# A change to a kernel

A Trainium2 kernel in raw Bass. Each change is traced through the code before it is run; then its result is given, and at the end why.

## The inputs

From the reference program:

~~~python
kernel_name = 'mk_conv_seq_d2_conv_nchw256_492b0d'
~~~

The reference program's inputs, by name, type and shape:

~~~text
x: float32 [16, 256, 32, 32]
L0_conv_w_qkv: float32 [768, 256]
L0_conv_w_proj: float32 [256, 256]
L0_conv_b_proj: float32 [256]
L0_conv_g1: float32 [256]
L0_conv_beta1: float32 [256]
L0_conv_g2: float32 [256]
L0_conv_beta2: float32 [256]
L0_conv_w1: float32 [1024, 256]
L0_conv_b1: float32 [1024]
L0_conv_w2: float32 [256, 1024]
L0_conv_b2: float32 [256]
L1_conv_wf: float32 [32, 256]
L1_conv_bf: float32 [32]
L1_conv_wg: float32 [32, 256]
L1_conv_bg: float32 [32]
L1_conv_wh: float32 [32, 256]
L1_conv_bh: float32 [32]
L1_conv_wv: float32 [256, 32]
L1_conv_bv: float32 [256]
L1_conv_gamma: float32 [1]
~~~

## The kernel

This version passes the check below. Parts that the changes do not touch are left out, as marked.

~~~python
from contextlib import ExitStack
import concourse.bass as bass
from concourse import mybir
F32 = mybir.dt.float32
F32R = mybir.dt.float32r
ALU = mybir.AluOpType
ACT = mybir.ActivationFunctionType
AX = mybir.AxisListType
P = 128
DH = 32
HI, LO = 0, 1
NEG = 3 * DH
CH = 512
EPS = 1e-5
DMA = 16
V_G1, V_BETA1, V_G2, V_BETA2, V_BPROJ, V_B1, V_B2, V_BV, V_BF, V_BG, V_BH, V_GAMMA, V_COLS = (
    0, 2, 4, 6, 8, 10, 18, 20, 22, 23, 24, 25, 26)
B_QK, B_V, B_PROJ, B_FFN, B_OUT, B_COLS = 0, 4, 6, 8, 16, 18
def attention_layers(nc, x, wqkv, wproj, w1, w2, wfgh, wv, vecs, out):
    IMGS, C, N = x.shape
    CT = C // P
    KT = N // P
    NCH = N // CH
    HEADS = C // DH
    G = P // DH
    GROUPS = HEADS // G
    HID = w1.shape[1]
    HT = HID // P
    SCALE = float(DH) ** -0.5
    assert (CT, KT, NCH, G, GROUPS, HT) == (2, 8, 2, 4, 2, 8)
def split_evenly(n, parts, i):
    return range(n * i // parts, n * (i + 1) // parts)
class Plan:
    def __init__(self, before, jobs, segments, places, more=True):
        self.jobs, self.segments, self.places, self.more = jobs, segments, places, more
        self.uses = [use for part in segments.values() for use in part]
# ... lines 37 to 39 left out
def attention_layers(nc, x, wqkv, wproj, w1, w2, wfgh, wv, vecs, out):
    IMGS, C, N = x.shape
    CT = C // P
    KT = N // P
    NCH = N // CH
    HEADS = C // DH
    G = P // DH
    GROUPS = HEADS // G
    HID = w1.shape[1]
    HT = HID // P
    SCALE = float(DH) ** -0.5
    assert (CT, KT, NCH, G, GROUPS, HT) == (2, 8, 2, 4, 2, 8)
    STEPS = NCH * KT
    L0_HALVES = GROUPS * STEPS * 2
    HALVES = L0_HALVES + KT
    PV = GROUPS * STEPS + KT
# ... lines 56 to 86 stand in the diff
                  "qk": [(name, n) for name in ("q0", "k0") for n in range(NCH)],
                  "maxima": maxima(0, range(ITEMS)) + [("turn", 0)]}, [0])
    LOOP = Plan(FIRST, LOOP_JOBS, loop_segments(True), [1, 0, 2])
    LAST = Plan(FIRST, [j for j in LOOP_JOBS if j not in NEXT], loop_segments(False), [1, 2], more=False)
    def job_done(pl, it, name):
        return pl.jobs_before + it * NJ + pl.jobs.index(name) + 1
    def uses_up_to(pl, it, use):
        return pl.uses_before + it * len(LOOP.uses) + pl.uses.index(use) + 1
# ... lines 95 to 98 left out
    with ExitStack() as ctx:
        def sb(name, shape, dt=F32):
            return ctx.enter_context(nc.sbuf_tensor(name, shape, dt))
        def sem(name):
            return ctx.enter_context(nc.semaphore(name))
        wqkv_s = sb("wqkv_s", [P, 2, CT, 3 * C], F32R)
        wproj_s = sb("wproj_s", [P, 2, CT, C], F32R)
# ... lines 106 to 110 left out
        vec = sb("vec", [P, V_COLS])
        bias = sb("bias", [P, B_COLS])
        avg = sb("avg", [P, P])
# ... lines 114 to 116 left out
        xin = sb("xin", [P, CT, N])
        y = sb("y", [P, CT, N])
        xc = sb("xc", [P, CT, N])
        sq = sb("sq", [P, CT, N])
# ... lines 121 to 125 left out
        vals1 = sb("vals1", [P, KT, DH])
        pr = sb("pr", [P, 4, 2, CH])
# ... lines 128 to 130 left out
        hid_hi = ks[:, G:2 * G, :].rearrange("p a (b c) -> p (a b) c", c=CH)
        hid_lo = qs[:, G:2 * G, :].rearrange("p a (b c) -> p (a b) c", c=CH)
        q0_stage, k0_stage = xc[:, :, :].bitcast(F32R), y[:, :, :].bitcast(F32R)
        stage1 = act[:, :, :, :].rearrange("p a t n -> p (a t) n")
        f_stack, g_stack = qs[:, G, :], ks[:, G, :]
# ... lines 136 to 141 stand in the diff
        att_o, att_d = lin[:, 2, 0, :], lin[:, 2, 1, :]
        vec_loaded = sem("vec_loaded")
        weights_loaded = sem("weights_loaded")
        consts_zeroed = sem("consts_zeroed")
# ... lines 146 to 150 left out
        x_next_loaded = sem("x_next_loaded")
        x_loaded = sem("x_loaded")
# ... lines 153 to 158 left out
        norm_split = [sem(f"norm_split{k}") for k in range(2)]
        job_ready = sem("job_ready")
        ring_ready = sem("ring_ready")
        ring_read = sem("ring_read")
        qk0_hi = sem("qk0_hi")
# ... lines 164 to 169 left out
        scores_ready = sem("scores_ready")
        exp_done = sem("exp_done")
        pv_done = sem("pv_done")
        vals_ready = sem("vals_ready")
# ... lines 174 to 184 stand in the diff
        hid_split = sem("hid_split")
        y2_ready = sem("y2_ready")
        y2_hi = sem("y2_hi")
        y2_split = sem("y2_split")
        fg_hi = sem("fg_hi")
        fg_stacked = sem("fg_stacked")
        x0_recip = sem("x0_recip")
        x0_ready = sem("x0_ready")
        x0_hi = sem("x0_hi")
        x0_split = sem("x0_split")
        out_ready = sem("out_ready")
# ... lines 196 to 202 stand in the diff
            READ[f"up{i // 4}_{i % 4}"] = (hid_ready, 2 * i + 2, 16)
        READ["q1"], READ["k1"] = (qk1_staged, 1, 2), (qk1_staged, 2, 2)
        READ["f"], READ["g"], READ["h"] = (fg_stacked, 1, 2), (fg_stacked, 2, 2), (vals1_ready, 1, 1)
        def wait_read(eng, pl, it, name):
            signal, value, per_image = READ[name]
# ... lines 208 to 220 stand in the diff
        raw_w1 = xc[:, :, :]
        prf = pr[:, :, :, :].rearrange("p a b c -> p (a b c)")
        raw_w2 = prf[:, 0:HT * C].rearrange("p (t c) -> p t c", c=C)
        raw_proj = prf[:, 2048:2048 + CT * C].rearrange("p (t c) -> p t c", c=C)
# ... lines 225 to 229 left out
        def _(sp):
# ... lines 231 to 249 left out
            def stack1(pl, it, heads):
                sp.wait_ge(qk1_staged, image_next(pl, it) * 2 + 2)
                stack(1, [stage1[:, i, :].bitcast(F32) for i in range(4)], heads)
            def place_negm(pl, it, grp):
                n = ITEMS if grp < 2 else KT
                sp.wait_ge(ring_read, uses_up_to(pl, it, ("turn", grp)))
                row = qs[NEG:NEG + 1, G * grp:G * grp + G, :] if grp < 2 else qs[NEG:NEG + 1, G:G + 1, :]
# ... lines 257 to 272 stand in the diff
                             ).then_inc(ones_ready, DMA)
                place_negm(pl, it, 2)
                if pl.more:
                    stack1(pl, it, range(1, G))
                for t in range(CT):
                    if t == CT - 1 and pl.more:
                        sp.wait_ge(job_ready, job_done(pl, it, f"out{t}"))
                        stack1(pl, it, [0])
                    sp.wait_ge(out_ready, it * CT + t + 1)
# ... lines 282 to 295 stand in the diff
            sp.wait_ge(y_free, 1 + IMGS * CT * DMA)
        @block.gpsimd
        def _(pool):
            nc.gpsimd.memset(avg[:, :], 1.0 / C).then_inc(consts_ready, 1)
# ... lines 300 to 309 left out
        def _(pe):
# ... lines 311 to 332 left out
            def triple(dst, w, cols, src, tok, tiles):
                n_mm = 0
                for t in tiles:
                    for a, b in ((HI, HI), (LO, HI), (HI, LO)):
                        last = pe.matmul(dst, w[:, a, t, cols], src[:, b, t, tok],
                                         start=n_mm == 0, stop=n_mm == 3 * len(tiles) - 1)
                        n_mm += 1
                return last
# ... lines 341 to 354 left out
            def values(half):
                for i in range(4):
                    last = keys_first(pair(f"vals{half}")[:, i // 2, (i % 2) * C:(i % 2) * C + C], nrm, 4 * half + i,
                                      wqkv_s[:, :, :, 2 * C:3 * C])
                last.then_inc(job_ready, 1)
            def ring(pl, it, segment, part=0, parts=1):
                uses = pl.segments[segment]
                for use in [uses[i] for i in split_evenly(len(uses), parts, part)]:
# ... lines 363 to 370 left out
                    if kind == "max":
# ... lines 372 to 379 left out
                        last = pe.matmul(bank, q[:, t * P:t * P + P], k[:, columns(n)], start=True, stop=True)
                    elif kind == "turn":
                        n = ITEMS if use[1] < 2 else KT
                        pe.wait_ge(max_ready, place_no(pl, it, use[1]))
                        last = pe.transpose(bank[0:n, 0:P], mxc[:, 0:n], ident[:, :])
                    elif kind == "mean":
                        _, k, n = use
# ... lines 387 to 400 stand in the diff
                        last = triple(bank, wqkv_s, slice(first, first + P), nrm, columns(use[1]), range(CT))
                    last.then_inc(ring_ready, 1)
            def half_scores(it, idx, cols):
                if idx >= 2:
                    pe.wait_ge(exp_done, it * HALVES + idx - 1)
                for i, (k, kt, q, n) in enumerate(cols):
                    last = pe.matmul(lin[:, idx % 2, i, :], k[0:NEG + 1, kt * P:kt * P + P],
# ... lines 408 to 413 left out
            def step_pv(it, g, s, between=lambda: None):
# ... lines 415 to 417 left out
                if kt == 0 and g + n > 0:
                    pe.wait_ge(den_copied, it * 4 + 2 * g + n)
                    pe.wait_ge(num_copied, it * 4 + 2 * g + n)
                for j in range(G):
                    pe.matmul(att_o[j * DH:j * DH + DH, :], vals[:, kt, (G * g + j) * DH:(G * g + j + 1) * DH],
                              pr[:, (idx + j // 2) % 4, j % 2, :], start=kt == 0, stop=kt == KT - 1)
                between()
                for j in range(G):
# ... lines 426 to 435 stand in the diff
                    last = triple(pair(name)[:, i, :], w1_s, slice(m * P, m * P + P), act, columns(n), range(CT))
                last.then_inc(job_ready, 1)
            def hidden_down(it, n):
                name = f"down{n}"
                for k in range(HT):
                    if k % 2 == 0:
                        pe.wait_ge(hid_split, it * 2 * 4 + n * 4 + k // 2 + 1)
                    for m in range(CT):
                        for i, (a, b) in enumerate(((HI, hid_hi), (LO, hid_hi), (HI, hid_lo))):
                            last = pe.matmul(pair(name)[:, m, :], w2_s[:, a, k, m * P:m * P + P], b[:, k, :],
                                             start=k == 0 and i == 0, stop=k == HT - 1 and i == 2)
                last.then_inc(job_ready, 1)
            def image(pl, it):
                pe.wait_ge(negm_placed, (pl.places_before + it * len(LOOP.places)) * DMA)
                pe.wait_ge(vals_ready, it * 2 + 2)
                for g in range(GROUPS):
                    if g == 1:
                        pe.wait_ge(negm_placed, place_no(pl, it, 1) * DMA)
                    for s in range(STEPS):
                        def beside(part):
                            ring(pl, it, g * STEPS + s, part, 4)
                        for p in range(2):
                            step_scores(it, g, s, p)
                            beside(p)
                        if s > 0:
                            step_pv(it, g, s - 1, lambda: beside(2))
                        else:
# ... lines 463 to 509 stand in the diff
                pe.wait_ge(negm_placed, place_no(pl, it, 2) * DMA)
                for kt in range(KT + 1):
                    if kt < KT:
                        half_scores(it, L0_HALVES + kt, [(g_stack, kt, f_stack, n) for n in range(NCH)])
# ... lines 514 to 525 left out
                for m in range(CT):
                    for n in range(NCH):
                        last = pe.matmul(pair(f"out{m}")[:, n, :], wv_s[:, m * P:m * P + P],
                                         x0s[:, columns(n)], start=True, stop=True)
                    last.then_inc(job_ready, 1)
                wait_read(pe, pl, it, "out1")
            pe.wait_ge(ones_ready, 1)
# ... lines 533 to 540 stand in the diff
            wait_read(pe, FIRST, 0, "k1")
            with pe.Fori(0, IMGS - 1) as it:
                image(LOOP, it)
            image(LAST, IMGS - 1)
        @block.scalar
        def _(sc):
# ... lines 547 to 549 left out
            def norm_square(pl, it, k, n):
                image = image_next(pl, it) if k == 0 else it
                sc.wait_ge(ring_read, uses_up_to(pl, it, ("mean", k, n)))
                nc.scalar.activation(sq[:, :, temps(k, n)], xc[:, :, columns(n)], ACT.Square).then_inc(squared[k], 1)
            def norm_guess(pl, it, k, n):
                image = image_next(pl, it) if k == 0 else it
                var, guess = sq[:, 0, temps(k, n)], sq[:, 1, temps(k, n)]
                sc.wait_ge(ring_read, uses_up_to(pl, it, ("var", k, n)))
                nc.scalar.activation(guess, var, ACT.Ln).then_inc(log_ready[k], 1)
                sc.wait_ge(log_ready[k], image * NCH + n + 1)
                nc.scalar.activation(guess, guess, ACT.Exp, scale=-0.5).then_inc(guess_ready[k], 1)
            def norm_hi(pl, it, k, n):
                image = image_next(pl, it) if k == 0 else it
# ... lines 563 to 575 stand in the diff
                nc.scalar.activation(stage1[:, slot, :], pair(name), ACT.Identity,
                                     bias=bias[:, col:col + 1]).then_inc(qk1_hi, 1)
            def vals_evac(pl, it, half):
                sc.wait_ge(job_ready, job_done(pl, it, f"vals{half}"))
                nc.scalar.copy(vals[:, 4 * half:4 * half + 4, :], pair(f"vals{half}")).then_inc(vals_ready, 1)
            def half_exp(it, idx, scale):
                sc.wait_ge(scores_ready, it * HALVES + idx + 1)
                if 4 <= idx < L0_HALVES:
                    sc.wait_ge(pv_done, it * PV + (idx - 4) // 2 + 1)
                elif idx >= L0_HALVES + 4:
                    sc.wait_ge(pv_done, it * PV + GROUPS * STEPS + idx - 4 - L0_HALVES + 1)
                nc.scalar.activation(pr[:, idx % 4, :, :], lin[:, idx % 2, :, :], ACT.Exp,
                                     scale=scale).then_inc(exp_done, 1)
            def den_copy(it, g, n):
                sc.wait_ge(pv_done, it * PV + (g * NCH + n + 1) * KT)
# ... lines 591 to 596 stand in the diff
                        wait_stacked(sc, it, 1, j)
                sc.wait_ge(quot_ready, it * 4 + 2 * g + n + 1)
                nc.scalar.copy(act[:, HI, g, columns(n)], quot).then_inc(quot_hi, 1)
# ... lines 600 to 663 stand in the diff
                    sc.wait_ge(job_ready, job_done(pl, it, name))
                    nc.scalar.activation(dst[0:3 * DH], pair(name)[0:3 * DH], ACT.Identity,
                                         bias=vec[0:3 * DH, V_BF + i:V_BF + i + 1]).then_inc(fg_hi, 1)
                sc.wait_ge(job_ready, job_done(pl, it, "h"))
# ... lines 668 to 674 left out
                sc.wait_ge(x0_ready, it * NCH + NCH)
                for r in (0, 2):
                    nc.scalar.copy(x0s[r * DH:r * DH + DH, :], x0).then_inc(x0_hi, 1)
            for n in range(NCH):
# ... lines 679 to 686 stand in the diff
            qk1_evac(FIRST, 0, "k1")
            with sc.Fori(0, IMGS - 1) as it:
                image(LOOP, it)
            image(LAST, IMGS - 1)
        @block.vector
        def _(ve):
            V = nc.vector
# ... lines 694 to 727 left out
            def ring(pl, it, segment):
                for use in pl.segments[segment]:
# ... lines 730 to 741 left out
                    elif kind == "turn":
                        n = ITEMS if use[1] < 2 else KT
                        ve.wait_ge(ring_ready, no)
                        if pl is not FIRST:
                            ve.wait_ge(negm_placed, (place_no(pl, it, use[1]) - 1) * DMA)
                        V.tensor_scalar(negm[0:n, :], bank[0:n, 0:P], -1.0, None, ALU.mult).then_inc(ring_read, 1)
                    elif kind == "mean":
# ... lines 749 to 759 stand in the diff
                        ve.wait_ge(qk0_hi, image_next(pl, it) * 4 + (0 if kind == "q0" else 2) + n + 1)
                        V.scalar_tensor_tensor(out=dst[:, 1, columns(n)], in0=bank, scalar=bias[:, col:col + 1],
                                               in1=dst[:, 0, columns(n)].bitcast(F32),
                                               op0=ALU.add, op1=ALU.subtract).then_inc(ring_read, 1)
            def norm_scale(pl, it, k, n):
                image = image_next(pl, it) if k == 0 else it
                a, r = sq[:, 0, temps(k, n)], sq[:, 1, temps(k, n)]
                base = (image * NCH + n) * 3
                ve.wait_ge(guess_ready[k], image * NCH + n + 1)
                V.scalar_tensor_tensor(out=a, in0=a, scalar=-0.5, in1=r, op0=ALU.mult, op1=ALU.mult).then_inc(newton[k], 1)
                ve.wait_ge(newton[k], base + 1)
                V.tensor_tensor(a, a, r, ALU.mult).then_inc(newton[k], 1)
                ve.wait_ge(newton[k], base + 2)
                V.scalar_tensor_tensor(out=a, in0=a, scalar=1.5, in1=r, op0=ALU.add, op1=ALU.mult).then_inc(newton[k], 1)
                ve.wait_ge(newton[k], base + 3)
                for t in range(CT):
                    last = V.tensor_tensor(xc[:, t, columns(n)], xc[:, t, columns(n)], a, ALU.mult)
                last.then_inc(normed[k], 1)
            def norm_lo(pl, it, k, n):
                image = image_next(pl, it) if k == 0 else it
                dst = nrm if k == 0 else act
                ve.wait_ge(normed_hi[k], image * NCH + n + 1)
                V.tensor_tensor(dst[:, LO, :, columns(n)], xc[:, :, columns(n)], dst[:, HI, :, columns(n)].bitcast(F32),
                                ALU.subtract).then_inc(norm_split[k], 1)
            def qk1_lo(pl, it, name):
                i, slot, col = (0, 0, B_QK + 1) if name == "q1" else (1, 2, B_QK + 3)
                ve.wait_ge(qk1_hi, image_next(pl, it) * 2 + i + 1)
                V.scalar_tensor_tensor(out=stage1[:, slot + 1, :], in0=pair(name).rearrange("p a b -> p (a b)"),
                                       scalar=bias[:, col:col + 1], in1=stage1[:, slot, :].bitcast(F32),
                                       op0=ALU.add, op1=ALU.subtract).then_inc(qk1_staged, 1)
            def num_copy(it, g, n):
                ve.wait_ge(pv_done, it * PV + (g * NCH + n + 1) * KT)
# ... lines 792 to 868 stand in the diff
                    rows = slice(row * DH, row * DH + DH)
# ... lines 870 to 878 stand in the diff
                V.reciprocal(sq[0:2 * DH, 0, 0:CH], att_o[2 * DH:4 * DH, :]).then_inc(x0_recip, 1)
                ve.wait_ge(x0_recip, it + 1)
                for n in range(NCH):
# ... lines 882 to 891 left out
            def y2_split_lo(it, n):
                ve.wait_ge(y2_hi, it * NCH + n + 1)
                V.tensor_tensor(act[:, LO, :, columns(n)], y[:, :, columns(n)], act[:, HI, :, columns(n)].bitcast(F32),
                                ALU.subtract).then_inc(y2_split, 1)
# ... lines 896 to 910 left out
def kernel(**inputs):
# ... lines 912 to 917 left out
    def columns(v):
        v = np.tile(v, P // v.size) if v.size < P else v
        return v.reshape(-1, P).T
# ... lines 921 to 935 left out
    args = [nc.dram_tensor(k, v.shape, F32, kind="ExternalInput").ap() for k, v in arrays.items()]
    args.append(nc.dram_tensor("out_y", (imgs, c, hh * ww), F32, kind="ExternalOutput").ap())
# ... lines 938 to 940 left out
~~~

## The check

Each version is built for the chip and then run in the instruction-level simulator with its race detector on. The run must end, and the outputs must be finite and agree with the reference within bounds. A version can fail by a data race, a semaphore race, a deadlock, NaN or inf, wrong values, a read of memory that it has not written, or a refusal by the build. The simulator fills memory that was never written with NaN and refuses most reads of bytes that still belong to an earlier tile. The race detector takes semaphore waits and drains, with what follows from them, as order. Queue order serves between TensorE's matmuls and transposes, except in the row-tile case below; on another engine it does not order a compute instruction's write after an earlier compute instruction's read, whatever the distance. It also counts as data races, when nothing orders them, two engines on one PSUM bank and 32-partition quadrant, reads included; two matmuls from different row tiles of one tiling mode into one bank and quadrant; and two Pool instructions in which different Q7 cores both read or both write the same 16 partitions, the cores being counted from each operand's start partition. A wait on an engine's compute instruction covers its earlier compute instructions. Most reads of SBUF or PSUM bytes last written under another tensor's name are refused, padding included.

## Change 1, to the kernel above

~~~diff
--- before.py
+++ after.py
@@ -56,31 +56,37 @@
     ITEMS = G * KT
     STACK = 6 * DMA
     NEXT = ("vals0", "vals1", "q1", "k1")
-    LOOP_JOBS = (["proj0", "vals0", "vals1", "proj1"] + [f"up0_{j}" for j in range(4)] + ["down0"]
+    LOOP_JOBS = (["up0_0", "up0_1", "vals0", "up0_2", "up0_3", "vals1", "down0"]
                  + [f"up1_{j}" for j in range(4)] + ["down1", "f", "g", "h", "q1", "k1", "out0", "out1"])
     PAIR = {name: i % 3 for i, name in enumerate(LOOP_JOBS)}
+    PAIR["out0"], PAIR["out1"] = 1, 2
     NJ = len(LOOP_JOBS)
-    assert NJ % 3 == 0
     def maxima(grp, items):
         return [("max", grp, it, n) for it in items for n in range(NCH)]
     HEAD_ORDER = [1, 2, 3, 0]
-    in_order = [j * KT + t for j in HEAD_ORDER for t in range(KT)]
+    SPREAD = {1: (6, 6, 4, 6, 1, 2, 6, 1, 3, 5, 6, 6, 3, 4, 5, 0), 0: (0, 0, 3, 5, 6, 6, 6, 6, 5, 3, 6, 4, 4, 5, 1, 4)}
+    assert all(sum(counts) == ITEMS * NCH for counts in SPREAD.values())
     def loop_segments(more):
+        maxima1 = maxima(1, [j * KT + t for j in HEAD_ORDER for t in range(KT)])
+        maxima0 = maxima(0, range(ITEMS))
         segments = {}
-        over = STEPS - 2
         for s in range(STEPS):
-            uses = maxima(1, [in_order[i] for i in split_evenly(ITEMS, over, s)]) if s < over else []
-            if s == over:
-                uses.append(("turn", 1))
+            segments[s] = [maxima1.pop(0) for _ in range(SPREAD[1][s])]
+            if s == STEPS - 1:
+                segments[s].append(("turn", 1))
             if more:
-                uses += {4: [("mean", 0, 0)], 5: [("var", 0, 0)], 7: [("mean", 0, 1)], 8: [("var", 0, 1)],
-                         12: [("q0", n) for n in range(NCH)], 13: [("k0", n) for n in range(NCH)]}.get(s, [])
-            segments[s] = uses
+                segments[s] += {2: [("mean", 0, 0)], 3: [("var", 0, 0)], 5: [("mean", 0, 1)], 6: [("var", 0, 1)],
+                                8: [("q0", 0)], 9: [("q0", 1)], 12: [("k0", 0)], 13: [("k0", 1)]}.get(s, [])
         for s in range(STEPS):
-            segments[STEPS + s] = maxima(0, split_evenly(ITEMS, over, s - 2)) if more and s >= 2 else []
-        segments["mean2"] = [("mean", 1, 0)]
-        segments["norm2"] = ([("turn", 0)] if more else []) + [("var", 1, 0), ("mean", 1, 1), ("var", 1, 1)]
-        segments["layer1"] = maxima(2, range(KT)) + [("turn", 2)]
+            segments[STEPS + s] = [maxima0.pop(0) for _ in range(SPREAD[0][s])] if more else []
+            segments[STEPS + s] += {11: [("proj", 0, m) for m in range(CT)], 12: [("mean", 1, 0)],
+                                    13: [("var", 1, 0)]}.get(s, [])
+        segments["turn"] = [("turn", 0)] if more else []
+        segments["proj"] = [("proj", 1, m) for m in range(CT)]
+        segments["mean2"] = [("mean", 1, 1)]
+        segments["var2"] = [("var", 1, 1)]
+        segments["layer1"] = maxima(2, range(KT))
+        segments["turn1"] = [("turn", 2)]
         return segments
     FIRST = Plan(None, list(NEXT),
                  {"mean": [("mean", 0, 0)], "mean, var": [("var", 0, 0), ("mean", 0, 1)], "var": [("var", 0, 1)],
@@ -136,6 +142,7 @@
         x0s = qs[0:3 * DH, G, :]
         den = sq[:, 0, 0:CH]
         quot = sq[:, 1, 0:CH]
+        guess = sq[:, 0, CH:2 * CH]
         x0 = sq[0:DH, 1, :]
         maxp = ctx.enter_context(nc.psum_tensor("maxp", [P, 2, CH], F32))
         lin = ctx.enter_context(nc.psum_tensor("lin", [P, 3, 2, CH], F32))
@@ -174,11 +181,12 @@
         vals1_ready = sem("vals1_ready")
         den_copied = sem("den_copied")
         num_copied = sem("num_copied")
-        recip_ready = sem("recip_ready")
+        den_log = sem("den_log")
+        den_guess = sem("den_guess")
+        recip_step = sem("recip_step")
         quot_ready = sem("quot_ready")
         quot_hi = sem("quot_hi")
         heads_ready = sem("heads_ready")
-        y_ready = sem("y_ready")
         y_free = sem("y_free")
         hid_ready = sem("hid_ready")
         hid_hi_ready = sem("hid_hi_ready")
@@ -196,7 +204,6 @@
         READ = {}
         for w in range(2):
             READ[f"vals{w}"] = (vals_ready, w + 1, 2)
-            READ[f"proj{w}"] = (y_ready, w + 1, NCH)
             READ[f"down{w}"] = (y2_ready, CT * (w + 1), NCH * CT)
             READ[f"out{w}"] = (out_ready, w + 1, CT)
         for i in range(8):
@@ -208,13 +215,16 @@
             eng.wait_ge(signal, (image_next(pl, it) if name in NEXT else it) * per_image + value)
         def wait_pair(eng, pl, it, name):
             before = [j for j in pl.jobs[:pl.jobs.index(name)] if PAIR[j] == PAIR[name]]
-            wait_read(eng, pl, it, before[-1])
+            if before:
+                wait_read(eng, pl, it, before[-1])
         def wait_stacked(eng, image, grp, head):
             eng.wait_ge(head_stacked[grp][head], (image + 1) * STACK)
         def pair(name):
             return lin[:, PAIR[name], :, :]
         def columns(n):
             return slice(n * CH, n * CH + CH)
+        def norm_source(k):
+            return xc if k == 0 else y
         def temps(k, n):
             return columns(1 if k == 0 else 1 - n)
         raw_qkv = y[:, :, 0:3 * C]
@@ -257,16 +267,14 @@
                 sp.dma_start(row.bitcast(F32).rearrange("p a (b c) -> p (a b) c", c=P),
                              negm[0:n, :].bitcast(F32)).then_inc(negm_placed, DMA)
             def image(pl, it):
-                if pl.more:
-                    following = x[bass.ds(it + 1, 1), :, :].rearrange("a (t p) n -> p (a t) n", p=P)
-                    sp.wait_ge(y_free, it * CT * DMA + 1)
-                    sp.dma_start(y[:, :, :], following).then_inc(x_next_loaded, DMA)
                 place_negm(pl, it, 1)
                 if pl.more:
                     sp.wait_ge(num_copied, it * 4 + 2)
                     stack0()
                     place_negm(pl, it, 0)
-                    sp.wait_ge(y_ready, it * NCH + NCH)
+                    following = x[bass.ds(it + 1, 1), :, :].rearrange("a (t p) n -> p (a t) n", p=P)
+                    sp.wait_ge(norm_split[1], it * NCH + NCH)
+                    sp.dma_start(xc[:, :, :], following).then_inc(x_next_loaded, DMA)
                     sp.dma_start(xin[:, :, :], following).then_inc(x_loaded, DMA)
                 sp.wait_ge(job_ready, job_done(pl, it, "down1"))
                 sp.dma_start(ks[NEG:NEG + 1, G:2 * G, :].bitcast(F32), ks[NEG:NEG + 1, 0:G, :].bitcast(F32)
@@ -282,14 +290,12 @@
                     sp.dma_start(out[bass.ds(it, 1), t * P:t * P + P, :].rearrange("a p n -> p (a n)"),
                                  y[:, t, :]).then_inc(y_free, DMA)
             sp.wait_ge(weights_ready, 1)
-            for dst, signal in ((y, x_next_loaded), (xin, x_loaded)):
+            for dst, signal in ((xc, x_next_loaded), (xin, x_loaded)):
                 sp.dma_start(dst[:, :, :], x[0, :, :].rearrange("(t p) n -> p t n", p=P)).then_inc(signal, DMA)
             sp.wait_ge(ring_read, uses_up_to(FIRST, 0, ("k0", NCH - 1)))
             stack0()
             stack1(FIRST, 0, HEAD_ORDER)
             place_negm(FIRST, 0, 0)
-            for j in range(G):
-                wait_stacked(sp, 0, 0, j)
             with sp.Fori(0, IMGS - 1) as it:
                 image(LOOP, it)
             image(LAST, IMGS - 1)
@@ -387,14 +393,20 @@
                         if k == 0:
                             pe.wait_ge(x_next_loaded, image * DMA + DMA)
                         else:
-                            pe.wait_ge(y_ready, it * NCH + n + 1)
+                            pe.wait_ge(ring_read, uses_up_to(pl, it, ("proj", n, CT - 1)))
                         for t in range(CT):
-                            last = pe.matmul(bank, avg[:, :], y[:, t, columns(n)], start=t == 0, stop=t == CT - 1)
+                            last = pe.matmul(bank, avg[:, :], norm_source(k)[:, t, columns(n)],
+                                             start=t == 0, stop=t == CT - 1)
                     elif kind == "var":
                         _, k, n = use
                         pe.wait_ge(squared[k], (image if k == 0 else it) * NCH + n + 1)
                         for t in range(CT):
                             last = pe.matmul(bank, avg[:, :], sq[:, t, temps(k, n)], start=t == 0, stop=t == CT - 1)
+                    elif kind == "proj":
+                        _, n, m = use
+                        if m == 0:
+                            pe.wait_ge(heads_ready, it * 4 + 3 + n)
+                        last = triple(bank, wproj_s, slice(m * P, m * P + P), act, columns(n), range(CT))
                     else:
                         first = 0 if kind == "q0" else C
                         pe.wait_ge(norm_split[0], image * NCH + use[1] + 1)
@@ -426,10 +438,6 @@
                     last = pe.matmul(att_d[j * DH:j * DH + DH, :], ones[:, :],
                                      pr[:, (idx + j // 2) % 4, j % 2, :], start=kt == 0, stop=kt == KT - 1)
                 last.then_inc(pv_done, 1)
-            def token_chunk(name, w, src, n):
-                for m in range(CT):
-                    last = triple(pair(name)[:, m, :], w, slice(m * P, m * P + P), src, columns(n), range(CT))
-                last.then_inc(job_ready, 1)
             def hidden_up(name, n, j):
                 for i in range(2):
                     m = 2 * j + i
@@ -463,47 +471,57 @@
                             beside(2)
                         beside(3)
                     step_pv(it, g, STEPS - 1)
-                pe.wait_ge(heads_ready, it * 4 + 3)
+                def up(n, j):
+                    if (n, j) not in ((0, 0), (0, 1)):
+                        wait_pair(pe, pl, it, f"up{n}_{j}")
+                    hidden_up(f"up{n}_{j}", n, j)
                 pe.wait_ge(exp_done, it * HALVES + L0_HALVES)
-                token_chunk("proj0", wproj_s, act, 0)
-                if pl.more:
-                    values(0)
-                ring(pl, it, "mean2")
+                pe.wait_ge(norm_split[1], it * NCH + 1)
+                up(0, 0)
+                up(0, 1)
+                ring(pl, it, "turn")
                 pe.wait_ge(den_copied, it * 4 + 4)
                 pe.wait_ge(num_copied, it * 4 + 4)
                 if pl.more:
+                    values(0)
+                up(0, 2)
+                ring(pl, it, "proj")
+                up(0, 3)
+                ring(pl, it, "mean2")
+                if pl.more:
+                    wait_pair(pe, pl, it, "vals1")
                     values(1)
-                pe.wait_ge(heads_ready, it * 4 + 4)
-                wait_read(pe, pl, it, "proj0")
-                token_chunk("proj1", wproj_s, act, 1)
-                ring(pl, it, "norm2")
-                for n in range(NCH):
-                    pe.wait_ge(norm_split[1], it * NCH + n + 1)
-                    for j in range(4):
-                        name = f"up{n}_{j}"
-                        if pl.more or (n, j) not in ((0, 0), (0, 1)):
-                            wait_pair(pe, pl, it, name)
-                        hidden_up(name, n, j)
-                    wait_pair(pe, pl, it, f"down{n}")
-                    hidden_down(it, n)
+                ring(pl, it, "var2")
+                wait_pair(pe, pl, it, "down0")
+                hidden_down(it, 0)
+                pe.wait_ge(norm_split[1], it * NCH + NCH)
+                for j in range(4):
+                    up(1, j)
+                wait_pair(pe, pl, it, "down1")
+                hidden_down(it, 1)
                 wait_pair(pe, pl, it, "f")
                 wait_pair(pe, pl, it, "g")
                 for n in range(NCH):
                     pe.wait_ge(y2_split, it * NCH + n + 1)
                     projection("f", wfg_s, slice(0, 3 * DH), act, [n])
                     projection("g", wfg_s, slice(3 * DH, 6 * DH), act, [n])
+                pe.wait_ge(fg_stacked, it * 2 + 2)
+                ring(pl, it, "layer1", 0, 4)
                 wait_pair(pe, pl, it, "h")
                 for k in range(KT):
                     last = keys_first(pair("h")[:, 0, k * DH:k * DH + DH], act, k, wh_s)
                 last.then_inc(job_ready, 1)
+                ring(pl, it, "layer1", 1, 4)
                 if pl.more:
                     wait_pair(pe, pl, it, "q1")
                     projection("q1", wqkv_s, slice(P, C), nrm)
-                pe.wait_ge(fg_stacked, it * 2 + 2)
-                ring(pl, it, "layer1")
+                ring(pl, it, "layer1", 2, 4)
                 if pl.more:
                     wait_pair(pe, pl, it, "k1")
                     projection("k1", wqkv_s, slice(C + P, 2 * C), nrm)
+                ring(pl, it, "layer1", 3, 4)
+                ring(pl, it, "turn1")
+                if pl.more:
                     wait_read(pe, pl, it, "k1")
                 wait_read(pe, pl, it, "h")
                 pe.wait_ge(ones_ready, 1 + (it + 1) * DMA)
@@ -533,8 +551,8 @@
             for segment in ("mean", "mean, var", "var", "qk"):
                 ring(FIRST, 0, segment)
             values(0)
+            wait_pair(pe, FIRST, 0, "vals1")
             values(1)
-            wait_pair(pe, FIRST, 0, "q1")
             projection("q1", wqkv_s, slice(P, C), nrm)
             projection("k1", wqkv_s, slice(C + P, 2 * C), nrm)
             ring(FIRST, 0, "maxima")
@@ -563,13 +581,14 @@
                 dst = nrm if k == 0 else act
                 sc.wait_ge(normed[k], image * NCH + n + 1)
                 nc.scalar.copy(dst[:, HI, :, columns(n)], xc[:, :, columns(n)]).then_inc(normed_hi[k], 1)
-            def qk0_evac(pl, it, name):
+            def qk0_evac(pl, it, name, n):
                 dst, col = (q0_stage, B_QK) if name == "q0" else (k0_stage, B_QK + 2)
-                for n in range(NCH):
-                    use = (name, n)
-                    sc.wait_ge(ring_ready, uses_up_to(pl, it, use))
-                    nc.scalar.activation(dst[:, 0, columns(n)], maxp[:, pl.uses.index(use) % 2, :], ACT.Identity,
-                                         bias=bias[:, col:col + 1]).then_inc(qk0_hi, 1)
+                use = (name, n)
+                if name == "k0" and pl is not FIRST:
+                    sc.wait_ge(y_free, it * CT * DMA + 1)
+                sc.wait_ge(ring_ready, uses_up_to(pl, it, use))
+                nc.scalar.activation(dst[:, 0, columns(n)], maxp[:, pl.uses.index(use) % 2, :], ACT.Identity,
+                                     bias=bias[:, col:col + 1]).then_inc(qk0_hi, 1)
             def qk1_evac(pl, it, name):
                 slot, col = (0, B_QK + 1) if name == "q1" else (2, B_QK + 3)
                 sc.wait_ge(job_ready, job_done(pl, it, name))
@@ -591,6 +610,12 @@
                 if g + n > 0:
                     sc.wait_ge(quot_ready, it * 4 + 2 * g + n)
                 nc.scalar.copy(den, att_d).then_inc(den_copied, 1)
+            def den_recip(it, g, n):
+                k = it * 4 + 2 * g + n
+                sc.wait_ge(den_copied, k + 1)
+                nc.scalar.activation(guess, den, ACT.Ln).then_inc(den_log, 1)
+                sc.wait_ge(den_log, k + 1)
+                nc.scalar.activation(guess, guess, ACT.Exp, scale=-1.0).then_inc(den_guess, 1)
             def quot_split(it, g, n):
                 if g + n == 0:
                     for j in range(G):
@@ -600,64 +625,72 @@
             def y2_split_hi(it, n):
                 sc.wait_ge(y2_ready, it * 2 * CT + CT * (n + 1))
                 nc.scalar.copy(act[:, HI, :, columns(n)], y[:, :, columns(n)]).then_inc(y2_hi, 1)
-            def beside(pl, it, s):
-                if s == 4:
-                    norm_square(pl, it, 0, 0)
-                elif s == 5:
-                    norm_guess(pl, it, 0, 0)
-                elif s == 6:
-                    norm_hi(pl, it, 0, 0)
-                elif s == 7:
-                    norm_square(pl, it, 0, 1)
-                elif s == 8:
-                    norm_guess(pl, it, 0, 1)
-                elif s == 9:
-                    norm_hi(pl, it, 0, 1)
-                elif s == 12:
-                    qk0_evac(pl, it, "q0")
-                elif s == 13:
-                    qk0_evac(pl, it, "k0")
+            def beside(pl, it, s, at):
+                when = (s, at)
+                if pl.more:
+                    for n in range(NCH):
+                        if when == (3 + 3 * n, 1):
+                            norm_square(pl, it, 0, n)
+                        elif when == (4 + 3 * n, 1):
+                            norm_guess(pl, it, 0, n)
+                        elif when == (5 + 3 * n, 1):
+                            norm_hi(pl, it, 0, n)
+                        elif when == (9 + n, 0):
+                            qk0_evac(pl, it, "q0", n)
+                        elif when == (13 + n, 0):
+                            qk0_evac(pl, it, "k0", n)
+                for (g, n), copy_at, guess_at, split_at in (((0, 0), KT, KT + 3, KT + 5),
+                                                            ((0, 1), STEPS, STEPS + 1, STEPS + 3),
+                                                            ((1, 0), STEPS + KT, STEPS + KT + 1, STEPS + KT + 2)):
+                    if when == (copy_at, 2):
+                        den_copy(it, g, n)
+                    elif when == (guess_at, 1):
+                        den_recip(it, g, n)
+                    elif when == (split_at, 1):
+                        quot_split(it, g, n)
+                if when == (STEPS + 13, 1):
+                    norm_square(pl, it, 1, 0)
+                elif when == (STEPS + 14, 1):
+                    norm_guess(pl, it, 1, 0)
+                elif when == (STEPS + 15, 1):
+                    norm_hi(pl, it, 1, 0)
+            def hidden(pl, it, i):
+                n, j = i // 4, i % 4
+                hid32 = pr[:, j, :, :]
+                sc.wait_ge(job_ready, job_done(pl, it, f"up{n}_{j}"))
+                if i >= 4:
+                    sc.wait_ge(hid_split, it * 8 + i - 3)
+                for e in range(2):
+                    nc.scalar.activation(hid32[:, e, :], pair(f"up{n}_{j}")[:, e, :],
+                                         ACT.Relu, bias=bias[:, B_FFN + 2 * j + e:B_FFN + 2 * j + e + 1]
+                                         ).then_inc(hid_ready, 1)
+                sc.wait_ge(hid_ready, it * 16 + 2 * i + 2)
+                if i == 4:
+                    sc.wait_ge(job_ready, job_done(pl, it, "down0"))
+                nc.scalar.copy(hid_hi[:, 2 * j:2 * j + 2, :], hid32).then_inc(hid_hi_ready, 1)
             def image(pl, it):
-                for g in range(GROUPS):
-                    for s in range(STEPS):
-                        for p in range(2):
-                            half_exp(it, (g * STEPS + s) * 2 + p, SCALE)
-                        if g == 0 and pl.more:
-                            beside(pl, it, s)
-                        if s == 0 and g > 0:
-                            den_copy(it, g - 1, 1)
-                        if s == 6 and g > 0:
-                            quot_split(it, g - 1, 1)
-                        if s == KT:
-                            den_copy(it, g, 0)
-                        if s == STEPS - 2:
-                            quot_split(it, g, 0)
+                for s in range(GROUPS * STEPS):
+                    beside(pl, it, s, 0)
+                    half_exp(it, 2 * s, SCALE)
+                    beside(pl, it, s, 1)
+                    half_exp(it, 2 * s + 1, SCALE)
+                    beside(pl, it, s, 2)
                 den_copy(it, 1, 1)
+                den_recip(it, 1, 1)
+                hidden(pl, it, 0)
+                quot_split(it, 1, 1)
+                hidden(pl, it, 1)
                 if pl.more:
                     vals_evac(pl, it, 0)
-                norm_square(pl, it, 1, 0)
+                hidden(pl, it, 2)
+                hidden(pl, it, 3)
+                norm_square(pl, it, 1, 1)
                 if pl.more:
                     vals_evac(pl, it, 1)
-                quot_split(it, 1, 1)
-                norm_guess(pl, it, 1, 0)
-                norm_square(pl, it, 1, 1)
-                norm_hi(pl, it, 1, 0)
                 norm_guess(pl, it, 1, 1)
                 norm_hi(pl, it, 1, 1)
-                for i in range(NCH * 4):
-                    n, j = i // 4, i % 4
-                    hid32 = pr[:, j, :, :]
-                    sc.wait_ge(job_ready, job_done(pl, it, f"up{n}_{j}"))
-                    if i >= 4:
-                        sc.wait_ge(hid_split, it * 8 + i - 3)
-                    for e in range(2):
-                        nc.scalar.activation(hid32[:, e, :], pair(f"up{n}_{j}")[:, e, :],
-                                             ACT.Relu, bias=bias[:, B_FFN + 2 * j + e:B_FFN + 2 * j + e + 1]
-                                             ).then_inc(hid_ready, 1)
-                    sc.wait_ge(hid_ready, it * 16 + 2 * i + 2)
-                    if i == 4:
-                        sc.wait_ge(job_ready, job_done(pl, it, "down0"))
-                    nc.scalar.copy(hid_hi[:, 2 * j:2 * j + 2, :], hid32).then_inc(hid_hi_ready, 1)
+                for i in range(4, 8):
+                    hidden(pl, it, i)
                 y2_split_hi(it, 0)
                 y2_split_hi(it, 1)
                 for i, (name, dst) in enumerate((("f", f_stack), ("g", g_stack))):
@@ -679,8 +712,9 @@
                 norm_square(FIRST, 0, 0, n)
                 norm_guess(FIRST, 0, 0, n)
                 norm_hi(FIRST, 0, 0, n)
-            qk0_evac(FIRST, 0, "q0")
-            qk0_evac(FIRST, 0, "k0")
+            for name in ("q0", "k0"):
+                for n in range(NCH):
+                    qk0_evac(FIRST, 0, name, n)
             vals_evac(FIRST, 0, 0)
             vals_evac(FIRST, 0, 1)
             qk1_evac(FIRST, 0, "q1")
@@ -749,11 +783,24 @@
                         n = use[2]
                         ve.wait_ge(ring_ready, no)
                         for t in range(CT):
-                            last = V.tensor_tensor(xc[:, t, columns(n)], y[:, t, columns(n)], bank, ALU.subtract)
+                            last = V.tensor_tensor(xc[:, t, columns(n)], norm_source(use[1])[:, t, columns(n)], bank,
+                                                   ALU.subtract)
                         last.then_inc(ring_read, 1)
                     elif kind == "var":
                         ve.wait_ge(ring_ready, no)
                         V.tensor_scalar(sq[:, 0, temps(*use[1:])], bank, EPS, None, ALU.add).then_inc(ring_read, 1)
+                    elif kind == "proj":
+                        _, n, m = use
+                        if n == 0 and m == 0:
+                            if pl.more:
+                                for j in range(G):
+                                    wait_stacked(ve, it + 1, 0, j)
+                            ve.wait_ge(y_free, it * CT * DMA + 1)
+                            ve.wait_ge(x_loaded, it * DMA + DMA)
+                        ve.wait_ge(ring_ready, no)
+                        V.scalar_tensor_tensor(out=y[:, m, columns(n)], in0=bank,
+                                               scalar=bias[:, B_PROJ + m:B_PROJ + m + 1], in1=xin[:, m, columns(n)],
+                                               op0=ALU.add, op1=ALU.add).then_inc(ring_read, 1)
                     else:
                         n = use[1]
                         dst, col = (q0_stage, B_QK) if kind == "q0" else (k0_stage, B_QK + 2)
@@ -792,77 +839,73 @@
                 if g + n > 0:
                     ve.wait_ge(heads_ready, it * 4 + 2 * g + n)
                 V.tensor_copy(quot, att_o).then_inc(num_copied, 1)
-            def recip(it, g, n, parts):
-                ve.wait_ge(den_copied, it * 4 + 2 * g + n + 1)
-                for q in parts:
-                    V.reciprocal(den[:, q * P:q * P + P], den[:, q * P:q * P + P]).then_inc(recip_ready, 1)
             def quotient(it, g, n):
                 k = it * 4 + 2 * g + n
-                ve.wait_ge(recip_ready, 4 * k + 4)
-                ve.wait_ge(num_copied, k + 1)
-                V.tensor_tensor(quot, quot, den, ALU.mult).then_inc(quot_ready, 1)
+                ve.wait_ge(den_guess, k + 1)
+                V.tensor_tensor(den, den, guess, ALU.mult).then_inc(recip_step, 1)
+                ve.wait_ge(recip_step, 2 * k + 1)
+                V.scalar_tensor_tensor(out=den, in0=den, scalar=-2.0, in1=guess, op0=ALU.add,
+                                       op1=ALU.mult).then_inc(recip_step, 1)
+                ve.wait_ge(recip_step, 2 * k + 2)
+                V.scalar_tensor_tensor(out=quot, in0=quot, scalar=-1.0, in1=den, op0=ALU.mult,
+                                       op1=ALU.mult).then_inc(quot_ready, 1)
             def quotient_lo(it, g, n):
                 ve.wait_ge(quot_hi, it * 4 + 2 * g + n + 1)
                 V.tensor_tensor(act[:, LO, g, columns(n)], quot, act[:, HI, g, columns(n)].bitcast(F32),
                                 ALU.subtract).then_inc(heads_ready, 1)
-            def quotient_steps(it, g, n, at):
-                if at == 0:
-                    num_copy(it, g, n)
-                elif at <= 4:
-                    recip(it, g, n, [at - 1])
-                elif at == 5:
-                    quotient(it, g, n)
-                elif at == 7:
-                    quotient_lo(it, g, n)
-            def residual(pl, it, n):
-                ve.wait_ge(job_ready, job_done(pl, it, f"proj{n}"))
+            def after_step(pl, it, s):
+                if pl.more:
+                    for n in range(NCH):
+                        if s == 4 + 3 * n:
+                            norm_scale(pl, it, 0, n)
+                        elif s == 5 + 3 * n:
+                            norm_lo(pl, it, 0, n)
+                for (g, n), copy_at, quotient_at, lo_at in (((0, 0), KT, KT + 4, KT + 5),
+                                                            ((0, 1), STEPS, STEPS + 2, STEPS + 3),
+                                                            ((1, 0), STEPS + KT, STEPS + KT + 1, STEPS + KT + 2)):
+                    if s == copy_at:
+                        num_copy(it, g, n)
+                    elif s == quotient_at:
+                        quotient(it, g, n)
+                    elif s == lo_at:
+                        quotient_lo(it, g, n)
+                if s == STEPS + 14:
+                    norm_scale(pl, it, 1, 0)
+                elif s == STEPS + 15:
+                    norm_lo(pl, it, 1, 0)
+            def hidden_lo(it, i):
+                j = i % 4
+                ve.wait_ge(hid_hi_ready, it * 8 + i + 1)
+                V.tensor_tensor(hid_lo[:, 2 * j:2 * j + 2, :], pr[:, j, :, :],
+                                hid_hi[:, 2 * j:2 * j + 2, :].bitcast(F32), ALU.subtract).then_inc(hid_split, 1)
+            def feed_forward_sum(pl, it, n):
+                ve.wait_ge(job_ready, job_done(pl, it, f"down{n}"))
                 for m in range(CT):
-                    last = V.scalar_tensor_tensor(out=y[:, m, columns(n)], in0=pair(f"proj{n}")[:, m, :],
-                                                  scalar=bias[:, B_PROJ + m:B_PROJ + m + 1], in1=xin[:, m, columns(n)],
-                                                  op0=ALU.add, op1=ALU.add)
-                last.then_inc(y_ready, 1)
+                    V.scalar_tensor_tensor(out=y[:, m, columns(n)], in0=pair(f"down{n}")[:, m, :],
+                                           scalar=vec[:, V_B2 + m:V_B2 + m + 1], in1=y[:, m, columns(n)],
+                                           op0=ALU.add, op1=ALU.add).then_inc(y2_ready, 1)
             def image(pl, it):
-                for g in range(GROUPS):
-                    for s in range(STEPS):
-                        ring(pl, it, g * STEPS + s)
-                        if g == 0 and pl.more:
-                            if s in (6, 9):
-                                norm_scale(pl, it, 0, 0 if s == 6 else 1)
-                            elif s in (7, 10):
-                                norm_lo(pl, it, 0, 0 if s == 7 else 1)
-                        if s < KT and g > 0:
-                            quotient_steps(it, g - 1, 1, s)
-                        elif s >= KT:
-                            quotient_steps(it, g, 0, s - KT)
+                for s in range(GROUPS * STEPS):
+                    ring(pl, it, s)
+                    after_step(pl, it, s)
                 num_copy(it, 1, 1)
-                if pl.more:
-                    for j in range(G):
-                        wait_stacked(ve, it + 1, 0, j)
-                ve.wait_ge(y_free, it * CT * DMA + 1)
-                ve.wait_ge(x_loaded, it * DMA + DMA)
-                residual(pl, it, 0)
+                ring(pl, it, "turn")
+                quotient(it, 1, 1)
+                hidden_lo(it, 0)
+                quotient_lo(it, 1, 1)
+                hidden_lo(it, 1)
+                ring(pl, it, "proj")
+                hidden_lo(it, 2)
                 ring(pl, it, "mean2")
-                recip(it, 1, 1, range(4))
-                quotient(it, 1, 1)
-                quotient_lo(it, 1, 1)
-                residual(pl, it, 1)
-                ring(pl, it, "norm2")
-                norm_scale(pl, it, 1, 0)
-                norm_lo(pl, it, 1, 0)
+                hidden_lo(it, 3)
+                ring(pl, it, "var2")
                 norm_scale(pl, it, 1, 1)
                 norm_lo(pl, it, 1, 1)
-                for n in range(NCH):
-                    for j in range(4):
-                        ve.wait_ge(hid_hi_ready, it * 8 + 4 * n + j + 1)
-                        V.tensor_tensor(hid_lo[:, 2 * j:2 * j + 2, :], pr[:, j, :, :],
-                                        hid_hi[:, 2 * j:2 * j + 2, :].bitcast(F32), ALU.subtract).then_inc(hid_split, 1)
-                    if n == 1:
-                        y2_split_lo(it, 0)
-                    ve.wait_ge(job_ready, job_done(pl, it, f"down{n}"))
-                    for m in range(CT):
-                        V.scalar_tensor_tensor(out=y[:, m, columns(n)], in0=pair(f"down{n}")[:, m, :],
-                                               scalar=vec[:, V_B2 + m:V_B2 + m + 1], in1=y[:, m, columns(n)],
-                                               op0=ALU.add, op1=ALU.add).then_inc(y2_ready, 1)
+                feed_forward_sum(pl, it, 0)
+                for i in range(4, 8):
+                    hidden_lo(it, i)
+                y2_split_lo(it, 0)
+                feed_forward_sum(pl, it, 1)
                 y2_split_lo(it, 1)
                 for i, (name, dst, row, col) in enumerate((("f", f_stack, 1, V_BF), ("g", g_stack, 2, V_BG))):
                     ve.wait_ge(fg_hi, it * 2 + i + 1)
@@ -870,9 +913,10 @@
                     V.scalar_tensor_tensor(out=dst[rows], in0=pair(name)[rows].rearrange("p a b -> p (a b)"),
                                            scalar=vec[rows, col:col + 1], in1=dst[rows].bitcast(F32),
                                            op0=ALU.add, op1=ALU.subtract).then_inc(fg_stacked, 1)
+                ring(pl, it, "layer1")
                 if pl.more:
                     qk1_lo(pl, it, "q1")
-                ring(pl, it, "layer1")
+                ring(pl, it, "turn1")
                 if pl.more:
                     qk1_lo(pl, it, "k1")
                 ve.wait_ge(pv_done, it * PV + PV)
~~~

### Trace

1. The diff, in order.
 - Plan: `LOOP_JOBS` drops proj and reorders, giving 19 jobs; `PAIR["out0"], PAIR["out1"]` become 1 and 2. `SPREAD` spreads the maxima, and ring segments gain `proj`, `turn`, `var2` and `turn1`.
 - `guess` is a new view of `sq[:, 0, CH:2*CH]`.
 - Semaphores: `recip_ready` and `y_ready` go; `den_log`, `den_guess` and `recip_step` come.
 - `wait_pair` tolerates an empty list; `norm_source(0)` is `xc`, `norm_source(1)` is `y`.
 - SP `image`: the load of the following image moves from the start, into `y`, to after `place_negm(pl, it, 0)`, into `xc`. In the prelude the first load goes to `xc`, and the `wait_stacked` loop goes.
 - PE: mean reads `norm_source`, proj moves to `maxp` banks, and the feed-forward and layer-1 order changes.
 - Scalar: `qk0_evac` per n, `den_recip`, new `beside`, `hidden`.
 - Vector: proj residual inside the ring, two-step Newton `quotient`, `after_step`.

2. Plan counts. `SPREAD[1]` runs 6, 12, 16, 22, 23, 25, 31, 32, 35, 40, 46, 52, 55, 59, 64, 64. `SPREAD[0]` runs 0, 0, 3, 8, 14, 20, 26, 32, 37, 40, 46, 50, 54, 59, 60, 64. `ITEMS * NCH` is 32 * 2 = 64, so the assertion holds. Uses per LOOP image: 64 + 1 + 8 = 73, + 64 = 137, + 4 = 141, turn 142, proj 144, mean2 145, var2 146, layer1 162, turn1 163. The total is odd, as the earlier 159 was, so the wrap from bank 0 to bank 0 is met the same way by the unchanged ring header, whose lines are left out.

3. Pairs. vals0 has index 2 and vals1 index 5, both pair 2. FIRST now has `wait_pair(pe, FIRST, 0, "vals1")`, which waits for the read of vals0. q1 has index 15, pair 0, and no earlier FIRST job uses pair 0. k1 has index 16, pair 1, also unused in FIRST. out0 on pair 1 follows the k1 read by `wait_read(pe, pl, it, "k1")` when `pl.more`. These close.

4. Does `guess` collide with the norm temporaries? For k = 0, `temps` is columns(1), used up to `norm_scale(0, 1)` at s = 7. Scalar reaches `norm_hi` at (8, 1), waiting on `normed[0]`, and first writes `guess` at (11, 1). For k = 1, n = 0, `norm_square` writes columns(1) at s = 29, after `quot_split` at s = 26 waited on `quot_ready`. `den_recip(it, 1, 1)` comes after `norm_hi(1, 0)`, which waited on `normed[1]`. `norm_square(1, 1)` overwrites `den` and `quot`; it waits for the ring_read of mean 1, 1, which Vector issues after `quotient_lo(it, 1, 1)`. Closed by semaphores.

5. Does the reciprocal come out right? With guess r ≈ 1/d: den = d·r, then (d·r − 2)·r, which is −r(2 − d·r), and quot·(−1)·den gives num·r(2 − d·r). Signs agree. The three Vector steps are separated by `recip_step` waits 2k+1 and 2k+2.

6. `xc` holds `q0_stage`, and mean 1, 0 overwrites it at s = 28. Vector's proj use at s = 27 first waits `wait_stacked(ve, it + 1, 0, j)` for all j when `pl.more`. That orders the stacking DMAs before the overwrite, and it also precedes the SP load, which waits on `norm_split[1]`. The removed prelude `wait_stacked` is covered for `xc` by this chain.

7. Now the moved load and its reader. SP writes: prelude, x[0] into `xc`, `x_next_loaded` = 16. In `image(LOOP, it)` the order is `place_negm(pl, it, 1)`, `sp.wait_ge(num_copied, it * 4 + 2)`, `stack0()`, `place_negm(pl, it, 0)`, then
 `sp.wait_ge(norm_split[1], it * NCH + NCH)` and `sp.dma_start(xc[:, :, :], following).then_inc(x_next_loaded, DMA)`, where `following` is x[it+1].
 The reader: segment 2 of the LOOP plan has `("mean", 0, 0)`, and PE executes `pe.wait_ge(x_next_loaded, image * DMA + DMA)`.

8. What is `image` there? The definition of `image_next` is left out, but its uses fix it. FIRST runs `norm_square(FIRST, 0, 0, n)` for image 0 and LOOP it = 0 needs the counts after it: `squared[0]` is already 2 and stands for a new use only if `image` is 1. The reading of `head_stacked` with `it + 1` on Vector for the stack made in image it agrees. The old load fits as well: issued at the start of image it, it brought the count to 16·(it + 2), exactly image·16 + 16 with image = it + 1.

9. Run it = 0. PE issues steps 0 and 1, then reaches segment 2 and waits for `x_next_loaded` >= 1·16 + 16 = 32. The count is 16. The only other increment is the SP load in image 0, behind `norm_split[1]` >= 2.
 `norm_split[1]` is incremented by `norm_lo(pl, it, 1, n)` on Vector, first at s = 31 and then after `ring(pl, it, "var2")`; both need PE ring uses from segments 28 onward. PE is stopped at segment 2.
 SP itself stops even earlier: `place_negm(pl, 0, 1)` waits for ring_read of `("turn", 1)`, which PE issues in segment 15.

10. Can anything else supply the 16? The SP `image` body is printed around the load, and only the prelude tuple `((xc, x_next_loaded), (xin, x_loaded))` and this line increment the semaphore. A middle trip would show the same gap: at it, the count is 16·(it + 1) against 16·(it + 2). In LAST no mean k = 0 exists; `Fori(0, IMGS - 1)` and the separate LOOP body are for several images.
 `x_loaded` by contrast closes: proj in image it waits for it·16 + 16, and the prelude gives 16.

11. Does anything fail before this point? In the FIRST phase, q0 and k0 staging go to `xc` and `y` after the norm splits, as needed. The weight staging `raw_w1` in `xc` lies before `sp.wait_ge(weights_ready, 1)`; its conversion lines are left out.

12. Weighing: the cycle is PE segment 2 → SP load → `norm_split[1]` → later PE segments. It holds on every schedule in the first loop trip. The other new accesses examined are ordered. The forecast is a simulator stop with PE waiting for `x_next_loaded` at 32 while it stands at 16.

Verdict before the run: it deadlocks (chance of passing: 3 in 100).

### Result

The version deadlocked.

~~~text
DeadlockException: Deadlock detected!
simulate(): machine quiescent with 15 timeline(s) still parked — deadlock:
  Core 0: SP waits for DVE, DVE waits for PE, PE waits for SP.
  The program has branches, so an instruction said to be still to come may never run.
  Core 0: SP is stuck at I-131 (DMACopy, kernel.py:267): ring_read (Sem126) is 89 and must be >= 146. DVE I-4809 (TensorReduce, kernel.py:770) adds 1 on each pass of its loop, and DVE is stuck in that loop at I-4873; 252 more instructions would add to it.
  Core 0: DVE is stuck at I-4873 (TensorTensor, kernel.py:786): ring_ready (Sem125) is 89 and must be >= 90. PE I-587 (Matmult, kernel.py:386) adds 1 on each pass of its loop, and PE is stuck in that loop at I-696; 252 more instructions would add to it.
  Core 0: PE is stuck at I-696 (Matmult, kernel.py:398): x_next_loaded (Sem108) is 16 and must be >= 32. SP I-176 (DMACopy, kernel.py:277) would add 16, but comes 30 instructions after I-131, where SP is stuck.
  Core 0: PL is stuck at I-6069 (EventSemaphore, just after kernel.py:313): barrier_Pool_Activation_PE_DVE_SP_gather (Sem96) is 0 and must be
~~~

## Trying a fix

Steps 7 to 9 found it: PE holds at `x_next_loaded` 16 against 32, behind SP's load at line 277. A repair must load x[it+1] into `xc` at the image's start; the patch also restores the removed `wait_stacked` loop, as a guard for stacking's reads of `xc`.

~~~diff
--- before.py
+++ after.py
@@ -268,4 +268,7 @@
                              negm[0:n, :].bitcast(F32)).then_inc(negm_placed, DMA)
             def image(pl, it):
+                if pl.more:
+                    following = x[bass.ds(it + 1, 1), :, :].rearrange("a (t p) n -> p (a t) n", p=P)
+                    sp.dma_start(xc[:, :, :], following).then_inc(x_next_loaded, DMA)
                 place_negm(pl, it, 1)
                 if pl.more:
@@ -273,7 +276,5 @@
                     stack0()
                     place_negm(pl, it, 0)
-                    following = x[bass.ds(it + 1, 1), :, :].rearrange("a (t p) n -> p (a t) n", p=P)
                     sp.wait_ge(norm_split[1], it * NCH + NCH)
-                    sp.dma_start(xc[:, :, :], following).then_inc(x_next_loaded, DMA)
                     sp.dma_start(xin[:, :, :], following).then_inc(x_loaded, DMA)
                 sp.wait_ge(job_ready, job_done(pl, it, "down1"))
@@ -297,4 +298,6 @@
             stack1(FIRST, 0, HEAD_ORDER)
             place_negm(FIRST, 0, 0)
+            for j in range(G):
+                wait_stacked(sp, 0, 0, j)
             with sp.Fori(0, IMGS - 1) as it:
                 image(LOOP, it)
~~~

The load now precedes every SP wait on segment 2, so PE sees 32 in the first trip. On later trips SP has already passed `norm_split[1]` for the preceding image before overwriting `xc`; on the first, the prelude waits cover the stacking reads. The `xin` load keeps its wait. The remaining risk is a second fault in the reordered ring and hidden jobs, which the deadlock hid; the printed order of those closes. Chance of passing: 84 in 100.

The patched version passed the check.

The check passes, so the cycle is gone; the patched version was not run on a chip. The patch cures the fault and keeps `xc` as the destination. It gives up only the load's late place, from which x[it+1] could never serve segment 2 of its own trip. The prelude waits hold SP once, before the loop; no run tested the moved load without them. The attempt said that a repair must load x[it+1] at the image's start; that is too strict. Another cure, not run, would load x[it+2] after `norm_split[1]`, with x[1] loaded in the prelude behind the `wait_stacked` loop and the last trip guarded.

## Why change 1 failed

The rule comes from the code and the message: a load must not sit behind waits that depend on its own reader. Before the change the load opened SP's `image`, ahead of `place_negm(pl, it, 1)`, and the prelude's `wait_stacked` loop guarded its destination. A chip would hang too: the Trainium skill's page on debugging hangs lists unsatisfiable semaphore waits as a cause.

The trace in hindsight. The forecast was right, for the right cause. Step 9 decided it, and the message confirms both stops that it names. It also settles step 8's inference that `image` is `it + 1` for k = 0. Steps 8, 9 and 10 hold, and so do step 2's sums. Step 2's bank wrap and step 11's weight staging rested on left-out lines; the passing run shows no fault there. Step 6's cover for the removed `wait_stacked` holds only with the late load; the patched version loads early and restores those waits. The trace named no second fault, and the passing run showed none.

To carry over. When a prefetch load is moved behind waits on its issuing queue, compute the semaphore value its first reader in the loop needs, then check that every wait ahead of the load, including those inside helpers, can be met before that reader runs.
